# A change to a kernel

A Trainium2 kernel in raw Bass. Each change is traced through the code before it is run; then its result is given, and at the end why.

## The inputs

From the reference program:

~~~python
kernel_name = 'mk_gnn_resnorm_d4_gnn_r16_5ee241'
~~~

The reference program's inputs, by name, type and shape:

~~~text
x: float32 [6250, 16]
src: int32 [200000]
dst: int32 [200000]
edge_attr_16: float32 [200000, 16]
edge_attr_8: float32 [200000, 8]
edge_type_8: int32 [200000]
node_vec1: float32 [6250, 1]
L0_gnn_W_msg: float32 [16, 256]
L0_gnn_b_msg: float32 [256]
L0_gnn_W_attn: float32 [16, 256]
L0_gnn_b_attn: float32 [256]
L1_gnn_W1: float32 [8, 16, 16]
L1_gnn_root1: float32 [16, 16]
L1_gnn_b1: float32 [16]
L1_gnn_W2: float32 [8, 16, 16]
L1_gnn_root2: float32 [16, 16]
L1_gnn_b2: float32 [16]
L2_gnn_W_msg_tp: float32 [16, 8, 16]
L2_gnn_W_msg_lin: float32 [16, 16]
L2_gnn_W_upd_tp: float32 [16, 16, 16]
L2_gnn_W_upd_lin: float32 [16, 16]
L3_gnn_edge_w: float32 [3, 8, 256]
L3_gnn_edge_b: float32 [3, 256]
L3_gnn_root_w: float32 [3, 16, 16]
L3_gnn_root_b: float32 [3, 16]
L3_gnn_bn_gamma: float32 [2, 16]
L3_gnn_bn_beta: float32 [2, 16]
L3_gnn_pred_w: float32 [16, 16]
L3_gnn_pred_b: float32 [16]
~~~

## The kernel

This version passes the check below. Parts that the changes do not touch are left out, as marked.

~~~python
from contextlib import ExitStack
import concourse.bass as bass
from concourse import mybir
F32 = mybir.dt.float32
I32 = mybir.dt.int32
I16 = mybir.dt.int16
BF16 = mybir.dt.bfloat16
F32R = mybir.dt.float32r
ALU = mybir.AluOpType
ACT = mybir.ActivationFunctionType
X = mybir.AxisListType.X
N, D = 6250, 16
EDGES, E = 200000, 200704
NP, NJ, JT = 6272, 56, 49
CH, T = 128, 1568
# ... lines 16 to 20 left out
BIG = 1e30
SKIP = 1 << 20
A7 = 784
# ... lines 24 to 30 stand in the diff
    def __init__(self, sem):
        self.sem, self.given, self.taken = sem, 0, 0
    def up(self, n=1):
        self.given += n
        return self.sem, n
    def now(self):
        return self.sem, self.given
    def next(self, n=1):
        self.taken += n
        return self.sem, self.taken
class Since:
    def __init__(self, sem):
        self.sem, self.base = sem, 0
    def at(self, n):
        return self.sem, n + self.base
# ... lines 46 to 54 left out
    def on(self, d):
        return Blk(self.i, self.k + d, self.n, self.tb, self.u)
    def count(self, per, more):
        return self.i * (self.u * per) + (self.k * per + more)
# ... lines 59 to 62 left out
def due(count):
    return not isinstance(count, int) or count > 0
# ... lines 65 to 84 left out
def program(nc, io, out):
    ctx = ExitStack()
    with ctx:
# ... lines 88 to 91 left out
        def again(signal_):
            signal_.taken = signal_.given
            return signal_
        def sb(name, shape, dt=F32, c=ctx):
            return c.enter_context(nc.sbuf_tensor(name, shape, dt))
        def dram(name, shape, dt=F32):
            return nc.dram_tensor(name, shape, dt, kind="Internal").ap()
        V, S, PE, PO, SP = nc.vector, nc.scalar, nc.tensor, nc.gpsimd, nc.sync
# ... lines 100 to 107 stand in the diff
        coefs = dram("type_coefficients", (CH, T, 8))
        typed = dram("source_and_type", (CH, T), I32)
        hots_d = dram("one_hot_rows_of_sources", (NBC * HG // 2, 128, 2, KT, 512), BF16)
        x_rows = dram("node_rows", (NP, D))
        x_first = dram("rows_where_runs_begin", (E, D))
        aggd = dram("agg_by_source", (8 * A7, D))
        keep = sb("keep", [CH, T + 1])
        dstf = sb("dstf", [CH, T])
# ... lines 116 to 119 left out
        before = sb("chain_mask", [CH, CH])
# ... lines 121 to 131 left out
        tn = sb("tn", [128, NJ, D])
# ... lines 133 to 142 left out
        PS = ctx.enter_context(nc.psum_tensor("PS", [128, 8, 512], F32))
        xT_ps = PS[:, 0:2, :].rearrange("p b c -> p (b c)")[:, 0:896]
        prod_ps = PS[:, 2:4, :].rearrange("p b c -> p (b c)")[:, 0:896]
        vd, pd = signal("vector_done"), signal("pool_done")
        v2t, t2v = signal("vector_result_for_tensor"), signal("tensor_result_for_vector")
        v2s, s2v = signal("vector_result_for_scalar"), signal("scalar_result_for_vector")
        setup = ExitStack()
# ... lines 150 to 154 left out
        nb = sb("nb", [CH, 2], F32, setup)
        fl = sb("fl", [CH, T, 3], F32, setup)
        st = sb("st", [CH, T + 1], F32, setup)
        tmp = sb("tmp", [CH, T], F32, setup)
        small = sb("small", [CH, 12], F32, setup)
        diag = sb("diag", [CH, CH], F32, setup)
        ldiag = sb("last_diag", [CH, CH], F32, setup)
        frow = sb("frow", [CH, CH], F32, setup)
        lrow = sb("last_row", [128, CH], F32, setup)
        le = sb("not_after", [128, JT, CH], F32, setup)
# ... lines 165 to 173 stand in the diff
        ea8_c = io["edge_attr_8"].rearrange("(p t) f -> p t f", p=CH)
        src_c = io["src"].rearrange("(p t) -> p t", p=CH)
        dst_blocks = io["dst"].rearrange("(b t) -> b t", t=32)
        cleared, consts = signal("cleared"), signal("constants")
        dst_in, src_in = signal("dst_loaded"), signal("src_loaded")
        init_up, flags_up = signal("initial_rows"), signal("flags")
        full_up, lasts_in, block_up, block_in = signal("chunk_of_node"), signal("lasts_got"), signal("block_of_node"), signal("blocks_got")
# ... lines 181 to 187 stand in the diff
            SP.wait_ge(*cleared.next(2))
            with nc.allow_non_contiguous_dma(reason="one word per chunk"):
                SP.dma_start(nbi[1:CH, 0:1], dst_c[0:CH - 1, T - 1:T]).then_inc(*dst_in.up(16))
# ... lines 191 to 194 left out
            for c in TWO:
                SP.dma_start(s_rows[c][E:E + 1, :], onerow[:, c * C2:c * C2 + C2]).then_inc(*s_init.up(16))
# ... lines 197 to 204 stand in the diff
            SP.wait_ge(*s_init.now())
            SP.wait_ge(*x_in.now())
            SP.wait_ge(*pick_out.now())
        def setup_pool():
# ... lines 209 to 220 left out
            PO.affine_select(out=ident[:, :], in_=ident[:, :], compare_op=ALU.not_equal, fill=1.0,
                             base=0, pattern=[[-1, 128]], channel_multiplier=1).then_inc(*consts.up())
            PO.affine_select(out=down[0][:, :], in_=down[0][:, :], compare_op=ALU.not_equal, fill=1.0,
                             base=-1, pattern=[[1, 128]], channel_multiplier=-1).then_inc(*consts.up())
            PO.affine_select(out=down[1][:, :], in_=down[1][:, :], compare_op=ALU.not_equal, fill=1.0,
                             base=127, pattern=[[128, 128]], channel_multiplier=-1).then_inc(*consts.up())
            PO.affine_select(out=valid[:, :], in_=valid[:, :], compare_op=ALU.is_ge, fill=0.0,
                             base=N - 1, pattern=[[-128, NJ]], channel_multiplier=-1).then_inc(*consts.up())
            PO.affine_select(out=group_mask[:, :], in_=group_mask[:, :], compare_op=ALU.is_ge, fill=0.0,
                             base=0, pattern=[[-16, 8]], channel_multiplier=1).then_inc(*pd.up())
            PO.wait_ge(*pd.now())
            PO.affine_select(out=group_mask[:, :], in_=group_mask[:, :], compare_op=ALU.is_ge, fill=0.0,
                             base=15, pattern=[[16, 8]], channel_multiplier=-1).then_inc(*consts.up())
        def setup_vector():
# ... lines 235 to 249 left out
            V.memset(pT[:, :, :, :], -1).then_inc(*pT_up.up())
            V.wait_ge(*dst_in.next(48))
            V.tensor_copy(dstf[:, :], dsti[:, :]).then_inc(*vd.up())
# ... lines 253 to 256 left out
            V.tensor_tensor(st[:, 1:T], dstf[:, 1:T], dstf[:, 0:T - 1], ALU.not_equal).then_inc(*vd.up())
            V.tensor_copy(first_of[:, :], dstf[:, 0:1]).then_inc(*vd.up())
            V.tensor_copy(last_of[:, :], dstf[:, T - 1:T]).then_inc(*vd.up())
# ... lines 260 to 264 left out
            V.tensor_scalar(tmp[:, :], dstf[:, :], first_of[:, 0:1], None, ALU.is_equal).then_inc(*vd.up())
            V.tensor_scalar(diag[:, :], ident[0:CH, 0:CH], first_of[:, 0:1], None, ALU.mult).then_inc(*v2t.up())
            V.tensor_scalar(ldiag[:, :], ident[0:CH, 0:CH], last_of[:, 0:1], None, ALU.mult).then_inc(*v2t.up())
# ... lines 268 to 279 left out
            V.tensor_scalar(s(EF), iop[0:CH, :], float(T), -1.0, ALU.mult, ALU.add).then_inc(*vd.up())
# ... lines 281 to 283 left out
            V.tensor_scalar(s(T1), s(EF), float(-SKIP), None, ALU.add).then_inc(*vd.up())
# ... lines 285 to 288 left out
            V.tensor_scalar(patch_sum[:, :], s(T1), float(SKIP), None, ALU.add).then_inc(*vd.up())
            V.wait_ge(*t2v.next())
            V.tensor_copy(lrow[:, :], PS[:, 2, 0:CH]).then_inc(*vd.up())
            V.wait_ge(*vd.now())
            V.tensor_tensor(le[:, :, :], bc(lrow[:, :], JT, 1), bc(nid[:, :], CH, 2), ALU.is_le).then_inc(*vd.up())
# ... lines 294 to 296 left out
            V.tensor_scalar(full[:, :], full[:, :], float(CH - 1), None, ALU.min).then_inc(*vd.up())
            V.wait_ge(*vd.now())
            V.tensor_copy(at_i[0][:, :], full[:, :]).then_inc(*full_up.up())
            V.wait_ge(*t2v.next())
            V.tensor_copy(frow[:, :], PS[0:CH, 0, 0:CH]).then_inc(*vd.up())
            V.tensor_scalar(diag[:, :], ident[0:CH, 0:CH], s(CCK), None, ALU.mult).then_inc(*v2t.up())
            V.wait_ge(*vd.now())
            V.tensor_scalar(before[:, :], frow[:, :], last_of[:, 0:1], None, ALU.is_equal).then_inc(*vd.up())
            V.wait_ge(*vd.now())
            V.tensor_tensor(before[:, :], before[:, :], tri[:, :], ALU.mult).then_inc(*vd.up())
# ... lines 307 to 327 stand in the diff
            PE.matmul(PS[:, 2, 0:CH], ones[0:CH, :], ldiag[:, :]).then_inc(*t2v.up())
            PE.matmul(PS[0:CH, 0, 0:CH], ones[0:CH, 0:CH], diag[:, :]).then_inc(*t2v.up())
            PE.wait_ge(*v2t.next())
# ... lines 331 to 340 stand in the diff
        setup_tensor()
        nc.all_engine_barrier()
        setup.close()
        L = ExitStack()
# ... lines 345 to 353 left out
        M = [sb(f"M{k}", [CH, TB0, C2], F32, L) for k in TWO]
# ... lines 355 to 378 left out
        def search_vector():
            at_most = g2[:, :, :].bitcast(F32)
            V.wait_ge(*lasts_in.next(16 * JT))
# ... lines 382 to 388 left out
            V.tensor_scalar(at_f[:, :], at_f[:, :], float(E // 32 - 1), None, ALU.min).then_inc(*vd.up())
            V.wait_ge(*vd.now())
            V.tensor_copy(at_i[1][:, :], at_f[:, :]).then_inc(*block_up.up())
        def search_vector_2():
            at_most = g3.bitcast(F32)
            V.wait_ge(*block_in.next(16 * JT))
# ... lines 395 to 398 left out
            V.scalar_tensor_tensor(out=upto[:, 1:], in0=at_f[:, :], scalar=32.0, in1=has[:, :],
                                   op0=ALU.mult, op1=ALU.add).then_inc(*v2t.up())
            V.wait_ge(*t2v.next())
            V.tensor_tensor(has[:, :], upto[:, 1:], PS[:, 0, 0:JT], ALU.is_gt).then_inc(*vd.up())
            V.tensor_scalar(at_f[:, :], upto[:, 1:], -1.0 - E, None, ALU.add).then_inc(*vd.up())
            V.tensor_scalar(begin_f[:, :], PS[:, 0, 0:JT], -float(SKIP), None, ALU.add).then_inc(*vd.up())
# ... lines 405 to 409 left out
            V.tensor_scalar(begin_idx[:, :], begin_f[:, :], float(SKIP), None, ALU.add).then_inc(*vd.up())
            V.tensor_scalar(end_idx[:, 0:JT], at_f[:, :], float(E), None, ALU.add).then_inc(*vd.up())
            V.wait_ge(*vd.now())
        def search_tensor():
            PE.wait_ge(*v2t.next())
            PE.matmul(PS[:, 0, 0:JT], down[0][:, :], upto[:, 1:], start=True, stop=False)
            PE.matmul(PS[:, 0, 0:JT], down[1][:, :], upto[:, 0:JT], start=False, stop=True).then_inc(*t2v.up())
# ... lines 417 to 422 left out
        def at(q):
            return 2 * (q % 4) + q // 4
# ... lines 425 to 503 left out
        def l0_tensor():
            def weigh(b, half, message):
# ... lines 506 to 512 left out
                for q in (2 * half, 2 * half + 1, 2 * half + 4, 2 * half + 5):
                    row = 32 * (q % 4)
                    mm = PE.matmul((wm if message else wa)[:, at(q) - 4 * half, :], efT[b.k][row:row + D + 1, q // 4, :],
                                   waug[row:row + D + 1, C2 * message:C2 * message + C2])
                mm.then_inc(l_wm if message else l_wa, 1)
# ... lines 518 to 522 left out
            def less_maxima(b, n):
                PE.wait_ge(l_bw, b.count(TB0 - 1, TB0 - 1 - n))
                mm = PE.matmul(PS[0:CH, 4 + n, :], minus[:, :], M[b.k % 2][:, n::4, :], start=False, stop=True)
                if n % 2 == 0:
                    mm.then_inc(l_le, 1)
# ... lines 528 to 555 left out
        def l0_scalar():
            def exp_half(b, half):
                S.wait_ge(l_le, b.count(2, 2 - half))
                if due(n := b.on(-U0).count(TB0, TB0)):
                    S.wait_ge(l_s, n)
                S.activation(PX[b.k][:, 0, 4 * half:4 * half + 4, :], below[:, 4 * half:4 * half + 4, :], ACT.Exp).then_inc(l_ex, 1)
# ... lines 562 to 573 left out
        def l0_vector():
            def logits(b, half):
# ... lines 576 to 578 left out
                V.wait_ge(l_wa, b.count(2, 2 - half))
# ... lines 580 to 719 left out
        def chain_tensor():
            for k in TWO:
                for c in range(3):
                    of = last_s[:, c - 1, 128 * k:128 * k + 128] if c else last_m[:, 128 * k:128 * k + 128]
# ... lines 724 to 747 left out
        def chain_vector():
# ... lines 749 to 751 left out
            for k in TWO:
# ... lines 753 to 758 left out
                V.tensor_tensor(w1[:, :], inT[:, 0, :], mT[k][:, 0, 1:], ALU.subtract).then_inc(*v2s.up())
                V.tensor_tensor(w2[:, :], mT[k][:, 0, 0:CH], rsc[:, :], ALU.add).then_inc(*vd.up())
                V.wait_ge(*vd.now())
                V.tensor_tensor(w2[:, :], w2[:, :], mT[k][:, 0, 1:], ALU.subtract).then_inc(*v2s.up())
# ... lines 763 to 765 left out
                for c in (1, 2):
                    V.tensor_tensor_scan(mT[k][:, c, 1:], w2[:, :], inT[:, c, :], 0.0, ALU.mult, ALU.add)\
                        .then_inc(*v2t.up())
                V.wait_ge(*t2v.next(3))
# ... lines 770 to 775 left out
            V.tensor_tensor(ea[:, 0, :], got[:, 0:C2], mt[:, :], ALU.subtract).then_inc(*v2s.up())
            V.tensor_tensor(ea[:, 1, :], carry[:, 0:C2], mt[:, :], ALU.subtract).then_inc(*v2s.up())
# ... lines 778 to 790 left out
        L = ExitStack()
# ... lines 792 to 820 left out
        def layernorm_vector(x, y):
# ... lines 822 to 828 left out
            V.tensor_tensor(x[:, :, :], x[:, :, :], bc(red[:, :], D, 2), ALU.subtract).then_inc(*vd.up())
            V.wait_ge(*vd.now())
            V.tensor_tensor(tn[:, :, :], x[:, :, :], x[:, :, :], ALU.mult).then_inc(*vd.up())
            V.wait_ge(*vd.now())
            V.tensor_reduce(red[:, :], tn[:, :, :], X, ALU.add).then_inc(*vd.up())
# ... lines 834 to 863 left out
        def times_tensor():
            PE.wait_ge(*bd_up.next())
            PE.wait_ge(*xT_up.next())
            for k in range(7):
                mm = PE.matmul(PS[:, 2 + k // 4, 128 * (k % 4):128 * (k % 4) + 128],
                               xT[:, 128 * k:128 * k + 128], blockdiag[:, :, :].rearrange("p g o -> p (g o)"))
            mm.then_inc(*prod_up.up())
        def row_sync(w):
            if row_used.taken < row_used.given:
                SP.wait_ge(*row_used.next())
            SP.dma_start(row_b[:, :], w.rearrange("(a n) -> a n", a=1).to_broadcast([128, D])).then_inc(*row_up.up(16))
        def aggregate_vector(n):
# ... lines 876 to 882 left out
            V.wait_ge(s_agg, 16 * JT * (n + 1))
# ... lines 884 to 889 left out
        L = ExitStack()
# ... lines 891 to 923 left out
        def coef_pool():
            PO.wait_ge(*lg_clear.next(2))
            PO.affine_select(out=lt[:, :], in_=lt[:, :], compare_op=ALU.is_gt, fill=0.0,
                             base=0, pattern=[[1, CH]], channel_multiplier=-1).then_inc(*lg_up.up())
            PO.affine_select(out=gt[:, :], in_=gt[:, :], compare_op=ALU.is_gt, fill=0.0,
                             base=0, pattern=[[-1, CH]], channel_multiplier=1).then_inc(*lg_up.up())
        def coef_tensor():
            for k in TWO:
                PE.wait_ge(*v2t.next())
                PE.matmul(PS[0:CH, k, 0:CH], ones[0:CH, 0:CH], dg[k][:, :]).then_inc(*t2v.up())
            PE.wait_ge(*v2t.next())
            for k in TWO:
                PE.matmul(PS[0:CH, 2 + k, 0:8], q_[2 * k][:, :], lastp[:, :], start=True, stop=False)
                PE.matmul(PS[0:CH, 2 + k, 0:8], q_[2 * k + 1][:, :], firstp[:, :], start=False, stop=True)\
                    .then_inc(*t2v.up())
        def coef_vector():
# ... lines 940 to 943 left out
            for k, of in enumerate((first_of, last_of)):
                V.tensor_scalar(dg[k][:, :], ident[0:CH, 0:CH], of[:, 0:1], None, ALU.mult).then_inc(*v2t.up())
            V.tensor_scalar(isf[:, :], dstf[:, :], first_of[:, 0:1], None, ALU.is_equal).then_inc(*vd.up())
            V.tensor_scalar(isl[:, :], dstf[:, :], last_of[:, 0:1], None, ALU.is_equal).then_inc(*vd.up())
# ... lines 948 to 954 left out
            V.wait_ge(*t2v.next(2))
# ... lines 956 to 958 left out
            for k, (row, of) in enumerate(((fr, last_of), (fr, first_of), (lr, last_of), (lr, first_of))):
                V.tensor_scalar(q_[k][:, :], row[:, :], of[:, 0:1], None, ALU.is_equal).then_inc(*vd.up())
# ... lines 961 to 965 left out
            for r in range(0, 8, 2):
                V.wait_ge(*vd.now())
                for k in TWO:
                    V.tensor_scalar(cnt[k][:, :], ty[:, :], float(r + k), None, ALU.is_equal).then_inc(*vd.up())
# ... lines 970 to 985 left out
            V.nop().then_inc(*v2t.up())
            V.wait_ge(*t2v.next(2))
# ... lines 988 to 1009 left out
            for r in range(8):
                V.scalar_tensor_tensor(out=coef_sb[:, :, r], in0=ty[:, :], scalar=float(r), in1=norm[:, :],
# ... lines 1012 to 1016 left out
        coef_tensor()
        coef_vector()
# ... lines 1019 to 1025 stand in the diff
        gi = sb("gi", [128, 8], F32)
        s_agg = sem("aggregated")
        s_row, every_up, wide_up = signal("table_rows_stored"), signal("every_weight_loaded"), signal("weights_spread")
# ... lines 1029 to 1032 left out
        def conv_constants_pool():
            PO.iota(pick[:, :], pattern=[[128, KT]], base=0, channel_multiplier=1,
# ... lines 1035 to 1037 left out
        def conv_constants_vector():
# ... lines 1039 to 1041 left out
            V.tensor_reduce(pick_row[:, :], gi[:, :], X, ALU.add).then_inc(*vd.up())
        conv_constants_pool()
        conv_constants_vector()
        def split_begin(x):
            V.tensor_scalar(tn[:, 0:JT, :], x[:, 0:JT, :], 4097.0, None, ALU.mult).then_inc(*vd.up())
            V.wait_ge(*vd.now())
            V.tensor_tensor(agg[:, 0:JT, :], tn[:, 0:JT, :], x[:, 0:JT, :], ALU.subtract).then_inc(*vd.up())
            V.wait_ge(*vd.now())
# ... lines 1050 to 1059 stand in the diff
                SP.dma_start(every[D * q:D * q + D, 0:8, :], weights).then_inc(*every_up.up(16))
                if always is not None:
                    SP.dma_start(every[D * q:D * q + D, 8, :], always).then_inc(*every_up.up(16))
        def wide_vector(R, wide):
            V.wait_ge(*every_up.next(16 * 8 * (R - 7)))
            for q in range(8):
                V.tensor_scalar(wide[:, q, :], every[:, 0:R, :].rearrange("p r o -> p (r o)"),
                                group_mask[:, q:q + 1], None, ALU.mult).then_inc(*wide_up.up())
        def expand_sync(table, rows):
            for k in range(7):
# ... lines 1070 to 1072 left out
                SP.dma_start(table.rearrange("(j p) f -> p j f", p=128)[:, 8 * k:8 * k + n, :],
                             rows[:, 8 * k:8 * k + n, :]).then_inc(*s_row.up(16))
            SP.wait_ge(*s_row.now())
        def expand_vector(R, rows, split):
# ... lines 1077 to 1079 left out
            for k in range(7):
                at = 4 * (k % 2)
                V.wait_ge(*tab_ps.next())
                V.tensor_copy(rows[:, 8 * k:8 * k + 8, :].rearrange("p (q s) n -> p q (s n)", s=2),
                              PS[:, at:at + 4, 0:2 * R * D]).then_inc(*tab_up.up())
# ... lines 1085 to 1087 left out
        def expand_tensor(R, x, wide):
# ... lines 1089 to 1091 left out
            for k in range(7):
# ... lines 1093 to 1095 left out
                for q in range(4):
                    mm = PE.matmul(PS[:, at + q, 0:2 * R * D], xT[:, 128 * k:128 * k + 128],
                                   wide[:, 2 * q:2 * q + 2, :].rearrange("p s n -> p (s n)"))
                mm.then_inc(*tab_ps.up())
        def expand_nodes(name, x, weights, hold):
            L = ExitStack()
            wide = sb(f"{name}wide", [128, 8, 8 * D], F32, hold)
            rows = sb(f"{name}rows", [128, NJ, 8 * D], F32, L)
# ... lines 1104 to 1112 left out
        h_ra, h_rb = pair("h_ra"), pair("h_rb")
        c_ix, c_co, c_st, h_ra, h_rb = ([Since(x) for x in two_] for two_ in (c_ix, c_co, c_st, h_ra, h_rb))
        c_sc, c_pr, c_al, c_tr, c_msg = (Since(sem(n)) for n in ("c_sc", "c_pr", "c_al", "c_tr", "c_msg"))
        c_kp, c_cr, c_run, c_tp = (Since(sem(n)) for n in ("c_kp", "c_cr", "c_run", "c_tp"))
        h_oh, h_cv, h_g, h_mk, h_sel = (Since(sem(n)) for n in ("h_oh", "h_cv", "h_pg", "h_mk", "h_sel"))
        c_gs = [[Since(x) for x in pair(n)] for n in ("c_typed_rows", "c_rows")]
        h_ld = [Since(x) for x in l_st]
# ... lines 1120 to 1125 stand in the diff
            R = 9 if both else 8
            make = no == 0 and not both
            Y0 = 0 if both else NG
            NSC, NTR = (6, 13) if both else (0, 6)
            index_c = src_c if both else typed
            table = table9 if both else table8.rearrange("n (r o) -> (n r) o", o=D)
            ix, co, hb, ra, rb2, wide, rows_x = [], [], [], [], [], [], []
            yr, yg, run, turned, kp, hot_ = [], [], [], [], [], []
            def early_buffers():
                for k in TWO:
# ... lines 1136 to 1138 left out
                    if make:
                        rb2.append(sb(f"{name}rb{k}", [128, 2048], I16, early))
                for k in range(4):
                    hb.append(sb(f"{name}hb{k}", [128, 2 if make else 1, KT, 512], BF16, early))
                wide.append(sb(f"{name}wide", [128, 8, R * D], F32, expanding))
                rows_x.append(sb(f"{name}rows", [128, NJ, R * D], F32, expanding))
            def buffers():
                for k in TWO:
                    if not both:
                        yr.append(sb(f"{name}yr{k}", [CH, NG, D], F32, L))
# ... lines 1149 to 1160 stand in the diff
            def groups(b, more):
                return b.count(HG, more)
            def some(b, first, n):
                return bass.ds(b.i * (2 * TBC) + b.k * TBC + first, n)
# ... lines 1165 to 1172 stand in the diff
                if due(n := b.on(-1).count(4 * KT, 2 * KT * half + 2 * KT)):
                    SP.wait_ge(*h_oh.at(n))
                    SP.nop(nofuse=True)
                SP.dma_start(rb2[half][:, :], rows(b, half, pick_b)).then_inc(h_rb[half].sem, 16)
            def load_high(b, half):
# ... lines 1178 to 1184 stand in the diff
                    SP.nop(nofuse=True)
                SP.dma_start(ix[b.k][:, :], index_c[:, some(b, 0, NG)]).then_inc(c_ix[b.k].sem, 16)
            def load_co(b):
                if due(n := groups(b.on(-2), HG)):
                    SP.wait_ge(*c_pr.at(n))
                    SP.nop(nofuse=True)
                    if both:
                        SP.wait_ge(*c_sc.at(b.on(-2).count(NSC, NSC)))
                        SP.nop(nofuse=True)
                SP.dma_start(co[b.k][:, :, :], edge[:, some(b, Y0, TBC - Y0), :]).then_inc(c_co[b.k].sem, 16)
            def conv_sync():
# ... lines 1196 to 1216 left out
                for k in TWO:
                    SP.wait_ge(*c_st[k].at(16 * NBC // 2))
            def conv_pool():
                def gather(b):
# ... lines 1221 to 1225 left out
                    for q in range(NG):
                        to = yg[b.k][:, q, :] if both else yr[b.k][:, q, :]
# ... lines 1228 to 1230 left out
            def conv_tensor():
                def pick_rows(b, q, m0, m1):
                    if m0 == 0:
                        PE.wait_ge(*h_cv.at(groups(b, q + 1)))
# ... lines 1235 to 1243 stand in the diff
                    if due(n := groups(b, q - 1)):
# ... lines 1245 to 1254 stand in the diff
                        if q < LAG:
                            if b:
                                weigh_rows(b, HG - LAG + q)
# ... lines 1258 to 1264 stand in the diff
                    steps(b.on(1) if b.on(1).exists() else None, b)
                loop(PE, body, **LOOP, first=first)
            def stored_rows(b, q):
                rows = hots_d[bass.ds(b.i * HG + (b.k * (HG // 2) + q // 2), 1), :, q % 2, :, :]
                return rows.rearrange("a p c e -> (a p) c e")
            def keep_rows(b, q):
                if make and kept(q):
# ... lines 1272 to 1280 left out
            def conv_scalar():
                def widen(b, q):
                    if make or not kept(q):
                        S.wait_ge(*h_oh.at(b.count(4 * KT, KT * (q // 2) + KT)))
# ... lines 1285 to 1288 left out
                    S.activation(hot_[q % 2][:, :, :], hb[q // 2 if make else q % 4][:, q % 2 if make else 0, :, :], ACT.Copy)\
                        .then_inc(h_cv.sem, 1)
                    keep_rows(b, q)
                def copy_always(b, q):
                    if both:
                        S.wait_ge(*c_pr.at(groups(b, q + 1)))
# ... lines 1295 to 1301 stand in the diff
                    S.wait_ge(*c_run.at(b.count(1, 1)))
                    if due(n := b.slot(16, 0)):
# ... lines 1304 to 1306 left out
                def steps(nx, b):
                    for p in range(HG):
                        if p < HG - 1:
                            if nx:
# ... lines 1311 to 1329 left out
                if make:
                    for k in range(4):
                        S.wait_ge(*h_ld[k].at(KEPT * NBC))
            def conv_vector():
                def one_hot(b, j, c):
# ... lines 1335 to 1339 left out
                    if c == 0:
                        if j % 2 == 0:
                            V.wait_ge(*h_rb[j // 2].at(b.count(16, 16)))
# ... lines 1343 to 1346 left out
                    to, of = hb[j][:, :, c, :], rb2[j // 2][:, at:at + 1024].rearrange("p (g e) -> p g e", g=2)
                    V.tensor_scalar(to, of, pick[:, c:c + 1], None, ALU.is_equal).then_inc(h_oh.sem, 1)
                def one_hots(nx, p, n):
                    if nx and n < 3 + p % 2:
# ... lines 1351 to 1362 stand in the diff
                    if q == 0:
                        V.wait_ge(*c_co[b.k].at(b.slot(16, 16)))
                        if due(n := b.on(-2).count(2, 2)):
                            V.wait_ge(*c_msg.at(n))
                    ts = slice(NG - Y0 + 4 * q, NG - Y0 + 4 * q + 4)
# ... lines 1368 to 1370 left out
                def scale_gathered(b, n):
                    ts = slice(4 * n, 4 * n + 4)
                    if n == 0:
                        V.wait_ge(*c_g[b.k].at(b.slot(16 * NG, 16 * NG)))
# ... lines 1375 to 1421 left out
                def add_typed(b, k):
                    y = yg[b.k]
                    if k == 0:
                        V.wait_ge(*c_g[b.k].at(b.slot(16 * NG, 16 * NG)))
# ... lines 1426 to 1496 left out
            def patch_tensor():
                PE.matmul(PS[0:CH, 0, 0:D], before[:, :], run[1][:, :, TBC - 1]).then_inc(*before_ps.up())
# ... lines 1499 to 1517 left out
            def prepare():
# ... lines 1519 to 1530 left out
                wide_vector(R, wide[0])
            def expand(x):
                expand_vector(R, rows_x[0], x)
                expand_sync(table9 if both else table8, rows_x[0])
                expand_tensor(R, x, wide[0])
                nc.all_engine_barrier()
                expanding.close()
            def whole():
# ... lines 1539 to 1545 stand in the diff
                conv_tensor()
                conv_scalar()
# ... lines 1548 to 1554 stand in the diff
                for of in c_g:
                    of.base += 16 * NG * NBC // 2
                for of, per in ((c_sc, NSC), (c_pr, HG), (c_al, HG * both), (c_tr, NTR), (c_msg, 2), (c_kp, 1), (c_cr, 1), (c_run, 1),
                                (c_tp, 1), (h_oh, 4 * KT * make), (h_cv, HG), (h_g, HG), (h_mk, HG), (h_sel, HG)):
                    of.base += per * NBC
# ... lines 1560 to 1573 left out
        def begin_sync():
            SP.wait_ge(*x_done.now())
            SP.nop(nofuse=True)
            SP.dma_start(x_rows.rearrange("(j p) f -> p j f", p=128), xn[:, 0:JT, :]).then_inc(*x_kept.up(16))
# ... lines 1578 to 1588 left out
        def conv_by_source(wide):
            L = ExitStack()
            G, HT, HX = TB // 4, TB // 2, TB // 4
            GX = HX * D
# ... lines 1593 to 1681 left out
            def m_tensor():
                def turn_x(b):
# ... lines 1684 to 1686 left out
                    for h in TWO:
                        mm = PE.transpose(x_ps[:, 128 * h:128 * h + 128],
                                          xs[:, HX * h:HX * h + HX, :].rearrange("p t f -> p (t f)"), ident[:, :])
                    mm.then_inc(c_turn, 1)
                def rows_of(b, h):
# ... lines 1692 to 1695 left out
                    for t0, t1 in ((0, 4), (4, HX)):
                        mm = PE.matmul(y_ps(h)[:, t0 * 128:t1 * 128], xt[0:GX, h, :],
                                       wide[0:GX, t0:t1, :].rearrange("p t n -> p (t n)"))
                    mm.then_inc(c_y, 1)
                def spread(b, q):
                    PE.wait_ge(c_lhs, b.count(2 * G, 2 * q + 2))
                    for two in TWO:
                        j = 2 * q + two
                        PE.wait_ge(c_wd, b.count(2 * G, j + 1))
                        for r in TWO:
                            for part in TWO:
                                for k in TWO:
                                    mm = PE.matmul(PS[:, 6 + k, 0:A7 // 2], lhs[(G * b.k + q) % 2][:, 2 * two + r, part, :],
                                                   hr[(2 * G * b.k + j) % 4][:, r, k * A7 // 2:(k + 1) * A7 // 2],
                                                   start=False, stop=False)
                        mm.then_inc(c_ag, 1)
# ... lines 1712 to 1715 left out
                def body(b):
                    nx = b.on(1) if b.on(1).exists() else None
# ... lines 1718 to 1786 left out
            def m_vector():
# ... lines 1788 to 1805 left out
                def weigh(b, h):
                    if h == 0:
                        V.wait_ge(m_co[b.k], b.slot(16, 16))
                    if h < 2:
                        V.wait_ge(c_y, b.count(2, h + 1))
                        ts = slice(HT + HX * h, HT + HX * h + HX)
                        rows = y_ps(h).rearrange("p (t r o) -> p t r o", t=HX, r=8)
                    else:
                        V.wait_ge(m_g[b.k], b.slot(16 * HT, 16 * HT))
                        ts = slice(0, HT)
                        rows = yg[b.k][:, ts, :].rearrange("p t (r o) -> p t r o", r=8)
# ... lines 1817 to 2024 left out
        def update_tensor():
            PE.wait_ge(*wu_in.next(16))
            for n in range(STEPS + 1):
                if n < STEPS:
# ... lines 2029 to 2031 left out
                    for k in range(4):
                        mm = PE.transpose(turned_ps(n)[:, 128 * k:128 * k + 128], zu[n % 4][:, 128 * k:128 * k + 128], ident[:, :])
                    mm.then_inc(*zu_turned.up())
                if n:
                    PE.wait_ge(zt_up.sem, zt_at + n)
                    for k in range(4):
                        mm = PE.matmul(PS[:, 4 + k // 2, (n - 1) * D:n * D], zuT[(n - 1) % 4][:, k, :], wu[:, k % 2, :],
# ... lines 2039 to 2180 left out
~~~

## The check

Each version is built for the chip and then run in the instruction-level simulator with its race detector on. The run must end, and the outputs must be finite and agree with the reference within bounds. A version can fail by a data race, a semaphore race, a deadlock, NaN or inf, wrong values, a read of memory that it has not written, or a refusal by the build. The simulator fills memory that was never written with NaN and refuses most reads of bytes that still belong to an earlier tile.

## Change 1, to the kernel above

~~~diff
--- before.py
+++ after.py
@@ -24,7 +24,8 @@
 TBC, NBC = 56, 28
 NG, HG = 24, 8
 NPK = TBC - NG
-A9, KT = 7, 7
+A8, KB, KT = 8, 6, 7
+ROWS = 128 * KB
 EPS = 1e-5
 TWO = range(2)
 class Signal:
@@ -100,8 +101,9 @@
         table8 = dram("node_table8", (NP, 8 * D))
         table9 = dram("node_table9", (NP, 9 * D))
         sums = dram("running_sums", (E + 8, D))
-        pick_a = dram("pick_a", (T, 128), I16)
-        pick_b = dram("pick_b", (T, 128), I16)
+        pick_a = dram("pick_group", (T, 128), I16)
+        pick_low = dram("pick_group_of_low_parts", (T, 128), I16)
+        pick_b = dram("pick_place", (T, 128), I16)
         s_rows = [dram("softmax_denominators", (E + 1, C2)), dram("softmax_numerators", (E + 1, C2))]
         m_rows = dram("softmax_maxima", (E, C2))
         flags = dram("edge_flags", (CH, T, 3))
@@ -165,9 +167,9 @@
         onerow = sb("onerow", [1, 2 * C2], F32, setup)
         zrow = sb("zrow", [1, 8 * D], F32, setup)
         si = sb("srci", [CH, T], I32, setup)
-        pab = [sb(f"pab{k}", [CH, T], F32, setup) for k in TWO]
+        pab = [sb(f"pab{k}", [CH, T], F32, setup) for k in range(3)]
         NT = (T + 127) // 128
-        pT = sb("pT", [128, NT, 2, 128], I16, setup)
+        pT = sb("pT", [128, NT, 3, 128], I16, setup)
         wd = [min(128, T - 128 * k) for k in range(NT)]
         FULL = 128 * (NT - 1)
         dst_c = io["dst"].rearrange("(p t) -> p t", p=CH)
@@ -181,7 +183,8 @@
         s_init, x_in = signal("rows_initialized"), signal("x_loaded")
         pT_up, pick_out = signal("pick_rows"), signal("picks_stored")
         def spread_at(k, n):
-            return PS[0:wd[k], (2 * k + n) // 4, 128 * ((2 * k + n) % 4):128 * ((2 * k + n) % 4) + CH]
+            at = (3 * k + n) % 32
+            return PS[0:wd[k], at // 4, 128 * (at % 4):128 * (at % 4) + CH]
         def setup_sync():
             SP.dma_start(dsti[:, :], dst_c).then_inc(*dst_in.up(16))
             SP.dma_start(si[:, :], src_c).then_inc(*src_in.up(16))
@@ -197,8 +200,8 @@
             SP.dma_start(sums[E:E + 8, :].rearrange("(a e) f -> a (e f)", a=1), zrow[:, :]).then_inc(*s_init.up(16))
             SP.wait_ge(*flags_up.next(3))
             SP.dma_start(flags, fl[:, :, :]).then_inc(*s_init.up(16))
-            SP.wait_ge(pT_up.sem, 2 * NT + 1)
-            for n, d_ in enumerate((pick_a, pick_b)):
+            SP.wait_ge(pT_up.sem, 3 * NT + 1)
+            for n, d_ in enumerate((pick_a, pick_low, pick_b)):
                 SP.dma_start(d_[0:FULL, :].rearrange("(k q) c -> q k c", q=128), pT[:, 0:NT - 1, n, :])\
                     .then_inc(*pick_out.up(16))
                 SP.dma_start(d_[FULL:T, :], pT[0:T - FULL, NT - 1, n, :]).then_inc(*pick_out.up(16))
@@ -307,21 +310,29 @@
             V.wait_ge(*t2v.next())
             V.tensor_copy(cc_row[:, :], PS[:, 1, 0:CH]).then_inc(*vd.up())
             V.wait_ge(*src_in.next(16))
-            V.tensor_copy(pab[1][:, :], si[:, :]).then_inc(*vd.up())
-            V.wait_ge(*vd.now())
-            V.tensor_scalar(pab[0][:, :], pab[1][:, :], float(128 * KT), None, ALU.is_ge).then_inc(*vd.up())
-            for k in range(2, A9):
+            V.tensor_copy(pab[2][:, :], si[:, :]).then_inc(*vd.up())
+            V.wait_ge(*vd.now())
+            V.tensor_scalar(pab[0][:, :], pab[2][:, :], float(ROWS), None, ALU.is_ge).then_inc(*vd.up())
+            V.tensor_scalar(pab[1][:, :], pab[2][:, :], float(A8 * ROWS), None, ALU.is_ge).then_inc(*vd.up())
+            for k in range(2, A8):
                 V.wait_ge(*vd.now())
-                V.scalar_tensor_tensor(out=pab[0][:, :], in0=pab[1][:, :], scalar=float(k * 128 * KT),
+                V.scalar_tensor_tensor(out=pab[0][:, :], in0=pab[2][:, :], scalar=float(k * ROWS),
                                        in1=pab[0][:, :], op0=ALU.is_ge, op1=ALU.add).then_inc(*vd.up())
             V.wait_ge(*vd.now())
-            V.scalar_tensor_tensor(out=pab[1][:, :], in0=pab[0][:, :], scalar=-128.0 * KT, in1=pab[1][:, :],
-                                   op0=ALU.mult, op1=ALU.add).then_inc(*v2t.up())
+            V.scalar_tensor_tensor(out=pab[2][:, :], in0=pab[0][:, :], scalar=-float(ROWS), in1=pab[2][:, :],
+                                   op0=ALU.mult, op1=ALU.add).then_inc(*vd.up())
+            V.wait_ge(*vd.now())
+            V.scalar_tensor_tensor(out=pab[0][:, :], in0=pab[1][:, :], scalar=-float(A8 - 1), in1=pab[0][:, :],
+                                   op0=ALU.mult, op1=ALU.add).then_inc(*vd.up())
+            V.wait_ge(*vd.now())
+            V.tensor_tensor(pab[1][:, :], pab[0][:, :], pab[1][:, :], ALU.add).then_inc(*v2t.up())
             V.wait_ge(*pT_up.now())
-            V.wait_ge(*t2v.next(2 * NT))
+            turned_of = t2v.taken
             for k in range(NT):
-                for n in TWO:
+                for n in range(3):
+                    V.wait_ge(t2v.sem, turned_of + 3 * k + n + 1)
                     V.tensor_copy(pT[0:wd[k], k, n, 0:CH], spread_at(k, n)).then_inc(*pT_up.up())
+            t2v.next(3 * NT)
             V.wait_ge(*vd.now())
         def setup_tensor():
             PE.wait_ge(*v2t.next(2))
@@ -331,10 +342,12 @@
             PE.matmul(PS[:, 1, 0:CH], ones[0:CH, :], diag[:, :]).then_inc(*t2v.up())
             PE.wait_ge(*v2t.next())
             for k in range(NT):
-                for n in TWO:
+                for n in range(3):
+                    if 3 * k + n >= 32:
+                        PE.wait_ge(pT_up.sem, 1 + 3 * k + n - 31)
                     PE.transpose(spread_at(k, n), pab[n][:, 128 * k:128 * k + wd[k]], ident[0:CH, 0:CH])\
                         .then_inc(*t2v.up())
-            PE.wait_ge(*pT_up.next(2 * NT + 1))
+            PE.wait_ge(*pT_up.next(3 * NT + 1))
         setup_sync()
         setup_pool()
         setup_vector()
@@ -1019,7 +1032,8 @@
         nc.all_engine_barrier()
         L.close()
         patch_g = sb("patch_g", [CH, D])
-        parts = sb("parts", [128, 2, KT, A9 * D], F32R)
+        parts = sb("parts", [128, 2, KB, A8 * D], F32R)
+        last_parts = sb("parts_of_last_rows", [128, 2 * D], F32R)
         pick = sb("pick", [128, KT], F32)
         pick_row = sb("pick_row", [128, 1], F32)
         every = sb("every_weight", [128, 9, D], F32)
@@ -1050,10 +1064,15 @@
             V.tensor_tensor(tn[:, 0:JT, :], tn[:, 0:JT, :], agg[:, 0:JT, :], ALU.subtract).then_inc(*vd.up())
             V.wait_ge(*vd.now())
         def split_part(x, c):
-            big_ = tn[:, 0:JT, :].rearrange("p (a c) f -> p c a f", c=KT)
-            src_ = x[:, 0:JT, :].rearrange("p (a c) f -> p c a f", c=KT)
-            V.tensor_copy(parts[:, 0, c, :].rearrange("p (a f) -> p a f", a=A9), big_[:, c, :, :]).then_inc(*vd.up())
-            V.tensor_tensor(parts[:, 1, c, :].rearrange("p (a f) -> p a f", a=A9), src_[:, c, :, :],
+            if c == KB:
+                big_, src_ = tn[:, A8 * KB, :], x[:, A8 * KB, :]
+                V.tensor_copy(last_parts[:, 0:D], big_).then_inc(*vd.up())
+                V.tensor_tensor(last_parts[:, D:2 * D], src_, big_, ALU.subtract).then_inc(*vd.up())
+                return
+            big_ = tn[:, 0:A8 * KB, :].rearrange("p (a c) f -> p c a f", c=KB)
+            src_ = x[:, 0:A8 * KB, :].rearrange("p (a c) f -> p c a f", c=KB)
+            V.tensor_copy(parts[:, 0, c, :].rearrange("p (a f) -> p a f", a=A8), big_[:, c, :, :]).then_inc(*vd.up())
+            V.tensor_tensor(parts[:, 1, c, :].rearrange("p (a f) -> p a f", a=A8), src_[:, c, :, :],
                             big_[:, c, :, :], ALU.subtract).then_inc(*vd.up())
         def every_sync(weights, always):
             for q in range(8):
@@ -1120,6 +1139,8 @@
         for x in h_ld:
             x.base = 32 * NB0 // U0
         LOOP = dict(n=NBC, tb=TBC)
+        PICKS = 2 * KB + 1
+        LOWEST = 6
         def conv(no, name, edge, weights, always=None):
             L, early, expanding = ExitStack(), ExitStack(), ExitStack()
             both = always is not None
@@ -1149,12 +1170,12 @@
                     yg.append(sb(f"{name}yg{k}", [CH, TBC - Y0, R * D], F32, L))
                     run.append(sb(f"{name}run{k}", [CH, D, TBC], F32, L))
                     turned.append(sb(f"{name}turned{k}", [CH, TBC, D], F32, L))
-                    kp.append(sb(f"{name}kp{k}", [CH, D, TBC], F32, L))
+                    kp.append(PS[0:CH, 2:4, :].rearrange("p b c -> p (b c)")[:, 0:D * TBC].rearrange("p (f t) -> p f t", f=D))
                     hot_.append(sb(f"{name}hot{k}", [128, KT, 512], F32R, L))
             def kept(q):
                 return True
             LAG = 2 if both else 1
-            mx = [dstf[0:A9 * D, 512 * k:512 * k + 512] for k in range(1 + LAG)]
+            mx = [dstf[:, 512 * k:512 * k + 512] for k in range(1 + LAG)]
             c_g = c_gs[both]
             sums_c = sums[0:E, :].rearrange("(p t) f -> p t f", p=CH)
             KEPT = 16 * sum(kept(q) for q in TWO)
@@ -1165,8 +1186,8 @@
             def weighed(q):
                 bank = (6, 0)[q % 2]
                 return PS[:, bank:bank + 2, :].rearrange("p g (t c) -> p (g t) c", c=256)
-            def rows(b, half, from_):
-                return from_[some(b, NG + 16 * half, 16), :].rearrange("(a t) c -> a (t c)", a=1).to_broadcast([128, 2048])
+            def rows(b, half, from_, n=128):
+                return from_[some(b, NG + 16 * half, 16), :].rearrange("(a t) c -> a (t c)", a=1).to_broadcast([n, 2048])
             def load_low(b, half):
                 if not make:
                     return
@@ -1178,7 +1199,8 @@
                 if due(n := groups(b.on(-1), 4 * half + 4)):
                     SP.wait_ge(*h_mk.at(n))
                     SP.nop(nofuse=True)
-                SP.dma_start(ra[half][:, :], rows(b, half, pick_a)).then_inc(h_ra[half].sem, 16)
+                SP.dma_start(ra[half][0:D, :], rows(b, half, pick_a, D)).then_inc(h_ra[half].sem, 16)
+                SP.dma_start(ra[half][D:128, :], rows(b, half, pick_low, 128 - D)).then_inc(h_ra[half].sem, 16)
             def load_ix(b):
                 if due(n := b.slot(16 * NG, 0)):
                     SP.wait_ge(*c_g[b.k].at(n))
@@ -1235,9 +1257,13 @@
                         if due(m := groups(b, q - 1)):
                             PE.wait_ge(*h_mk.at(m))
                     for m in range(m0, m1):
-                        mm = PE.matmul(PS[0:A9 * D, 4 + q % 2, :], parts[:, m % 2, m // 2, :],
-                                       hot_[q % 2][:, m // 2, :], start=(m == 0), stop=(m == 2 * KT - 1))
-                    if m0 < m1 == 2 * KT:
+                        if m == LOWEST:
+                            PE.matmul(PS[0:2 * D, 4 + q % 2, :], last_parts[:, :], hot_[q % 2][:, KB, :], start=False, stop=False)
+                            continue
+                        n = m - (m > LOWEST)
+                        mm = PE.matmul(PS[:, 4 + q % 2, :], parts[:, n % 2, n // 2, :],
+                                       hot_[q % 2][:, n // 2, :], start=(m == 0), stop=(m == PICKS - 1))
+                    if m0 < m1 == PICKS:
                         mm.then_inc(h_g.sem, 1)
                 def weigh_rows(b, q):
                     PE.wait_ge(*h_mk.at(groups(b, q + 1)))
@@ -1245,10 +1271,10 @@
                         PE.wait_ge(*(c_al if both else c_pr).at(n))
                     for r in range(4):
                         mm = PE.matmul(weighed(q)[:, r, 0:R * D], mx[q % (1 + LAG)][:, 128 * r:128 * r + 128],
-                                       every[0:A9 * D, 0:R, :].rearrange("p r o -> p (r o)"))
+                                       every[:, 0:R, :].rearrange("p r o -> p (r o)"))
                     mm.then_inc(h_sel.sem, 1)
                 def steps(nx, b):
-                    at = 2 * KT if both else 9
+                    at = PICKS if both else 9
                     for q in range(HG):
                         if nx:
                             pick_rows(nx, q, 0, at)
@@ -1258,7 +1284,7 @@
                         elif nx:
                             weigh_rows(nx, q - LAG)
                         if nx:
-                            pick_rows(nx, q, at, 2 * KT)
+                            pick_rows(nx, q, at, PICKS)
                 def first(b):
                     steps(b, None)
                 def body(b):
@@ -1295,7 +1321,7 @@
                         S.activation(yg[b.k][:, NG + 4 * q:NG + 4 * q + 4, 8 * D:], weighed(q)[:, :, 8 * D:9 * D], ACT.Copy)\
                             .then_inc(c_al.sem, 1)
                 def keeps(b):
-                    if due(n := b.on(-2).count(1, 1)):
+                    if due(n := b.on(-1).count(1, 1)):
                         S.wait_ge(*c_run.at(n))
                     S.activation(kp[b.k][:, :, 1:], bc(keep[:, some(b, 1, TBC - 1)], D, 1), ACT.Copy).then_inc(c_kp.sem, 1)
                 def turn(b):
@@ -1351,12 +1377,12 @@
                         one_hot(nx, (p + 3) // 2 if p % 2 else (p + 2) // 2, n if p % 2 else 4 + n)
                 def mask(b, q):
                     if q % 4 == 0:
-                        V.wait_ge(*h_ra[q // 4].at(b.count(16, 16)))
+                        V.wait_ge(*h_ra[q // 4].at(b.count(32, 32)))
                     V.wait_ge(*h_g.at(groups(b, q + 1)))
                     if due(n := groups(b, q - 1 if q < 2 else q - LAG)):
                         V.wait_ge(*h_sel.at(n))
-                    V.scalar_tensor_tensor(out=mx[q % (1 + LAG)][:, :], in0=ra[q // 4][0:A9 * D, 512 * (q % 4):512 * (q % 4) + 512],
-                                           scalar=pick_row[0:A9 * D, 0:1], in1=PS[0:A9 * D, 4 + q % 2, :],
+                    V.scalar_tensor_tensor(out=mx[q % (1 + LAG)][:, :], in0=ra[q // 4][:, 512 * (q % 4):512 * (q % 4) + 512],
+                                           scalar=pick_row[:, 0:1], in1=PS[:, 4 + q % 2, :],
                                            op0=ALU.is_equal, op1=ALU.mult).then_inc(h_mk.sem, 1)
                 def scale_picked(b, q):
                     V.wait_ge(*h_sel.at(groups(b, q + 1)))
@@ -1539,7 +1565,7 @@
                 buffers()
                 for k in TWO:
                     V.memset(run[k][:, :, :], 0.0).then_inc(*vd.up())
-                    V.memset(kp[k][:, :, 0:1], 0.0).then_inc(*vd.up())
+                V.memset(kp[0][:, :, 0:1], 0.0).then_inc(*vd.up())
                 V.wait_ge(*vd.now())
                 conv_sync()
                 conv_pool()
@@ -1548,7 +1574,9 @@
                 conv_vector()
                 for of in c_ix + c_co + c_st:
                     of.base += 16 * NBC // 2
-                for of in h_ra + make * h_rb:
+                for of in h_ra:
+                    of.base += 32 * NBC
+                for of in make * h_rb:
                     of.base += 16 * NBC
                 for of in h_ld:
                     of.base += 32 * NBC
~~~

### Trace

1. The hunks, in order.
   - Constants: `A9, KT = 7, 7` becomes `A8, KB, KT = 8, 6, 7`, with `ROWS` = 768.
   - DRAM: `pick_low` is added and two tables are renamed.
   - Setup buffers: `pab` has three tiles and `pT` has three planes.
   - `spread_at`: 39 transposes go onto 32 PSUM slots.
   - `setup_sync`: waits for `3 * NT + 1` and stores three tables.
   - `setup_vector`: new group arithmetic, and one `t2v` wait per copy.
   - `setup_tensor`: three transposes per k, with a `pT_up` wait from index 32.
   - `parts` is [128, 2, 6, 128]; `last_parts` [128, 32] is new; `split_part` gets a branch.
   - `conv`: `PICKS` = 13, `LOWEST` = 6, `kp` moves to PSUM banks 2 and 3, `mx` uses 128 partitions, `ra` is filled by two DMAs, `keeps` waits for block b-1, and `h_ra` counts 32 per block.

2. Group arithmetic. For s < 6144, `pab[0]` counts k in 1..7 with s >= 768k, which is s // 768. For s in 6144..6271 it is 7, so `pab[2]` becomes s - 5376, that is 768..895, which is chunk 6. `pab[1]` is then 1 and `pab[0]` becomes 7 - 7 = 0; the last `tensor_tensor` makes `pab[1]` = 1. For other rows `pab[0]` = `pab[1]` = group. Each dependent instruction is preceded by `V.wait_ge(*vd.now())`, and the final one increments `v2t` after both earlier tiles are complete. The values are right.

3. Do the last 128 rows come out right? `last_parts` puts high parts on output partitions 0..15 and low parts on 16..31. `ra` holds 0 on partitions 0..15 and 1 on 16..127 for such a row. Provided `pick_row` is p // 16 (its filling is partly left out), both halves pass the mask. `every[:, 0:R, :]` repeats the weights for q in 0..7 over all 128 partitions, so the product adds high and low. An ordinary group 1 row passes only on 16..31. This closes.

4. Matmul indices. m = 0..5 gives n = 0..5, m = 6 is the `last_parts` matmul, and m = 7..12 gives n = 6..11, chunk 5 part 1 at the end. The start at m = 0 covers all four quadrants of the bank; the 32-row matmul with `start=False` then adds. With `at` = 9 the second call runs m = 9..12 and sets `mm`; with `at` = 13 the second call is empty and `m0 < m1` is false. `tn[:, 48, :]` lies inside NJ = 56. The call sites of `split_part` are left out.

5. `h_ra`. Each half's semaphore gets 16 + 16 per block. `mask` waits for `b.count(32, 32)`, that is 32, 64, ..., 896 at block 27, and the base moves by 32 * 28 = 896. The full total is needed before `ra` is read, and the next load waits for `h_mk` of the previous block. Both partition ranges together cover 0..127. Closed on the printed lines.

6. `kp` in PSUM: 16 * 56 = 896 fp32 words over banks 2 and 3. The printed PE writes in `conv` use banks 4 and 5 (`pick_rows`) and 6, 7, 0, 1 (`weighed`). Both entries of `kp` alias one area, and `keeps` now waits for `c_run` of b-1, the previous scan. Could that wait close a cycle? The call position in the scalar `steps` is left out, so no finding rests on it. The memset of column 0 and the first scalar write share banks; whether `keeps(0)` is preceded by a wait reaching back to the memset also depends on those lines. This stays open.

7. Space in conv: old `parts` took 2 * 7 * 112 * 4 = 6272 bytes; new `parts` and `last_parts` take 6144 + 128 = 6272. `kp` leaves SBUF. Setup grows by 6272 for `pab` and 13 * 128 * 2 = 3328 for `pT`; its total cannot be formed from the printed lines.

8. The transposes in setup. NT = 13, so the index runs 0..38. `at = (3 * k + n) % 32` and the bank is `at // 4`, so four transposes share a bank: 0..3 in bank 0, 4..7 in bank 1, up to 28..31 in bank 7. Index 32..38 returns to banks 0 and 1. Reuse of bytes: index 32 waits for `pT_up` >= 1 + 32 - 31 = 2, which is the memset plus copy 0. Index 38 waits for 8, copy 6. Slot bytes are therefore free before they are overwritten. No cycle arises: copy j needs transpose j, and transpose j >= 32 needs only copy j - 32. The last copy brings `pT_up` to 40, which both SP and PE expect.

9. Is the order enough for the bank? The old text had `V.wait_ge(*t2v.next(2 * NT))`, so no copy began before all transposes had landed. The new text has `V.wait_ge(t2v.sem, turned_of + 3 * k + n + 1)` inside the loop. For k = 0, n = 0, VectorE waits for transpose 0 alone and then reads `PS[0:128, 0, 0:128]`. PE has no wait between transposes 0 and 31, so transposes 1, 2 and 3 write `PS[0:128, 0, 128:512]`, the same bank and quadrants, with nothing ordering them against copy 0. The Trainium skill's PSUM page says that a TensorE write and a VectorE read in one bank and quadrant collide even on disjoint columns, that the hardware does not arbitrate, and that the guard must be by bank and quadrant rather than by address.

10. Could another wait order them? Before the loop VectorE waits for `pT_up.now()`, the memset only. PE's `v2t.next()` precedes all the transposes. Neither says anything about transposes 1..3 relative to copy 0. A middle trip is the same: copy 16 (bank 4, slot 0) waits for transpose 16, while transposes 17..19 may still be running.

11. The wrapped trips meet it again. Transpose 32 is released by the completion of copy 0 and writes columns 0..127 of bank 0; copy 1 follows on VectorE at once and reads columns 128..255 of bank 0. Transpose 33 likewise runs against copies 2 and 3. The `pT_up` wait guards bytes and leaves three copies of the same bank outstanding.

12. Does the rest of the kernel keep banks apart? `expand_tensor` alternates four-bank groups, `pick_rows` alternates banks 4 and 5, and the setup matmuls go to banks 2, 0 and 1, one per result. The setup spread is the place where a reader is released inside a bank that PE is still filling.

13. Weighing. The arithmetic, masking, matmul split and `h_ra` counts hold on the printed lines. The `kp` move has an open ordering question in left-out lines. The fault that the printed lines do establish is the PE and VectorE access to one PSUM bank without order, from the first copy in setup onward, before any convolution. If the detector looks only at overlapping bytes, it would not be reported, because the bytes themselves are ordered. The forecast is a PSUM bank conflict in the setup transposes.

Verdict before the run: it fails with a data race (chance of passing: 24 in 100).

### Result

The version failed with a data race.

~~~text
PsumBankConflict: PSUM bank conflict (core 0): DVE READ(PS) and the earlier PE WRITE(PS) both use PSUM bank 0, partitions 0-31, and nothing orders them: the earlier instruction is PE instruction #7 and engine DVE is only synchronized with PE instructions through #4.
Prior Instruction I-277 :  PE Matmult out=[dt.float32@PS_set+384:[[4096, 128], [1, 128]]] in=[dt.float32@ident_set:[[128, 128], [1, 128]], dt.float32@pab0_set+128:[[1568, 128], [1, 128]]] start_tensor_calc=True stop_tensor_calc=True is_transpose=True tile_size=(128, 128) tile_position=(0, 0)  update:S[tensor_result_for_vector]++1
Current Instruction I-190 : DVE TensorCopy wait:S[tensor_result_for_vector]>=4 out=[dt.int16@pT_set:[[4992, 128], [1, 128]]] in=[dt.float32@PS_set:[[4096, 128], [1, 128]]]  update:S[pick_rows]++1
~~~

## Why change 1 failed

Another version passed the same check. Against the failing version:

~~~diff
--- before.py
+++ after.py
@@ -330,7 +330,8 @@
             turned_of = t2v.taken
             for k in range(NT):
                 for n in range(3):
-                    V.wait_ge(t2v.sem, turned_of + 3 * k + n + 1)
+                    if 3 * k + n in (0, 32):
+                        V.wait_ge(t2v.sem, turned_of + min(3 * k + n + 32, 3 * NT))
                     V.tensor_copy(pT[0:wd[k], k, n, 0:CH], spread_at(k, n)).then_inc(*pT_up.up())
             t2v.next(3 * NT)
             V.wait_ge(*vd.now())
@@ -343,8 +344,8 @@
             PE.wait_ge(*v2t.next())
             for k in range(NT):
                 for n in range(3):
-                    if 3 * k + n >= 32:
-                        PE.wait_ge(pT_up.sem, 1 + 3 * k + n - 31)
+                    if 3 * k + n == 32:
+                        PE.wait_ge(pT_up.sem, 1 + 32)
                     PE.transpose(spread_at(k, n), pab[n][:, 128 * k:128 * k + wd[k]], ident[0:CH, 0:CH])\
                         .then_inc(*t2v.up())
             PE.wait_ge(*pT_up.next(3 * NT + 1))
~~~

The change let each copy out of PSUM start as soon as its own transpose was done, while PE was still filling the same bank. The lines are `V.wait_ge(t2v.sem, turned_of + 3 * k + n + 1)` and the PE loop, which has no wait below index 32. Three earlier `t2v.next()` calls make `turned_of` 3, so copy 0 waits for 4, the `>=4` of I-190: three matmuls and transpose 0. PE #7 is transpose 3 (`PS_set+384`, `pab0_set+128`: k = 1, n = 0). With `at // 4` it lies in bank 0, beside the columns that copy 0 reads.

In the code before the change `V.wait_ge(*t2v.next(2 * NT))` held every copy until all 26 transposes were done. Both repair hunks cure the fault. Copies 0..31 wait for 32 transposes, transposes 32..38 wait for `1 + 32` (the memset and 32 copies), and the last copies wait for all 39.

The deciding rule is in the message (same bank and partitions, nothing orders them) and in the Trainium skill's PSUM page: a TensorE write and a VectorE read of one bank and quadrant at the same time collide even on disjoint columns, the hardware does not arbitrate, and readers mostly get wrong data. A chip would be harmed whenever the two overlap in time (not run).

The trace in hindsight. The forecast was right. Step 9 decided it: copy 0 waits only for transpose 0, and transposes 1, 2 and 3 share its bank; the message names transpose 3. Step 13's doubt about a detector that "looks only at overlapping bytes" is settled: it goes by bank and partitions. Step 11's wrapped trips are a second place of the same fault (not run, as the first conflict came before); the passing version orders them with `1 + 32` and the wait for all 39. Step 6's `kp` question rested on left-out lines; the repair leaves that code alone and passed, which closes it for the simulator only. Step 12's `expand_tensor` banks also rested partly on left-out lines.

To carry over. When one wait for a whole batch of PSUM transposes is split into a wait per result, check which results share a 2 KiB bank and quadrant: the reader must wait for every PE write still to come into that bank that is not itself held behind the copy, and PE for every copy still reading it, not just for the same columns.
